# A change to a kernel

A Trainium2 kernel in raw Bass for eight cores. Each change is traced through the code before it is run; then its result is given, and at the end why.

## The inputs

From the reference program:

~~~python
kernel_name = 'mk_prb_d1_jaxref_r8_709e4a'
_drawn_inputs = setup_inputs
def setup_inputs(seed: int=0):
    np.random.seed(seed)
    _w = jnp.asarray
    def _L0_attn_setup():
        import jax, jax.numpy as jnp
        import numpy as np
        B, S, D = (4, 256, 256)
        H, HD = (16, 128)
        key = jax.random.key(seed)
        ks = jax.random.split(key, 5)
        sd = 1.0 / np.sqrt(D)
        return {'hidden_states': jax.random.normal(ks[0], (B, S, D), dtype=jnp.float32), 'Wq': jax.random.uniform(ks[1], (D, H * HD), jnp.float32, -sd, sd), 'Wk': jax.random.uniform(ks[2], (D, H * HD), jnp.float32, -sd, sd), 'Wv': jax.random.uniform(ks[3], (D, H * HD), jnp.float32, -sd, sd), 'Wo': jax.random.uniform(ks[4], (H * HD, D), jnp.float32, -sd, sd)}
    _L0_attn_in = _L0_attn_setup()
    def _L0_ffn_setup():
        import jax, jax.numpy as jnp
        import numpy as np
        HID = 256
        INTER = 1024
        NEXP = 8
        TOPK = 2
        EPS = 1e-05
        def _mock_fused_moe(x, selected_experts, routing_weights, expert_weight):
            y = jnp.einsum('bsh,hd->bsd', x, expert_weight)
            scale = routing_weights.sum(axis=-1, keepdims=True)
            return y * scale
        key = jax.random.key(seed)
        ks = jax.random.split(key, 6)
        s = lambda fan_in: 1.0 / np.sqrt(fan_in)
        return {'hidden_states': jax.random.normal(ks[0], (4, 512, HID), dtype=jnp.float32), 'gate_w': jax.random.uniform(ks[1], (HID, NEXP), jnp.float32, -s(HID), s(HID)), 'up_w': jax.random.uniform(ks[2], (HID, INTER), jnp.float32, -s(HID), s(HID)), 'down_w': jax.random.uniform(ks[3], (INTER, HID), jnp.float32, -s(INTER), s(INTER)), 'expert_weight': jax.random.normal(ks[4], (HID, HID), dtype=jnp.float32), 'ln_gamma': jnp.ones((HID,), jnp.float32), 'ln_beta': jnp.zeros((HID,), jnp.float32)}
    _L0_ffn_in = _L0_ffn_setup()
    _d = {'L0_attn_hidden_states': _L0_attn_in['hidden_states'], 'L0_attn_Wq': _L0_attn_in['Wq'], 'L0_attn_Wk': _L0_attn_in['Wk'], 'L0_attn_Wv': _L0_attn_in['Wv'], 'L0_attn_Wo': _L0_attn_in['Wo'], 'L0_ffn_gate_w': _L0_ffn_in['gate_w'], 'L0_ffn_up_w': _L0_ffn_in['up_w'], 'L0_ffn_down_w': _L0_ffn_in['down_w'], 'L0_ffn_expert_weight': _L0_ffn_in['expert_weight'], 'L0_ffn_ln_gamma': _L0_ffn_in['ln_gamma'], 'L0_ffn_ln_beta': _L0_ffn_in['ln_beta']}
    _x0 = _d['L0_attn_hidden_states']
    _d['L0_attn_hidden_states'] = jax.random.normal(jax.random.fold_in(jax.random.key(seed), 1), (4, 1024, 256), dtype=_x0.dtype)
    del _x0
    return _d
def setup_inputs(seed=0):
    import zlib
    import numpy as np
    out = dict(_drawn_inputs(seed))
    spreads = {'L0_ffn_ln_gamma': (1.0, 0.2), 'L0_ffn_ln_beta': (0.0, 0.1)}
    factors = {}
    for name, (base, spread) in spreads.items():
        noise = np.random.default_rng([zlib.crc32(name.encode()), seed]).standard_normal(out[name].shape)
        drawn = base * np.exp(spread * noise) if base else spread * noise
        out[name] = jnp.asarray(drawn.astype(out[name].dtype))
    for name, factor in factors.items():
        out[name] = (out[name] * factor).astype(out[name].dtype)
    return out
~~~

## The kernel

This version passes the check below. Parts that the changes do not touch are left out, as marked.

~~~python
from contextlib import ExitStack
import numpy as np
import concourse.bass as bass
import concourse.mybir as mybir
F32 = mybir.dt.float32
F32R = mybir.dt.float32r
I32 = mybir.dt.int32
ALU = mybir.AluOpType
ACT = mybir.ActivationFunctionType
CORES = 8
B, S, D = 4, 1024, 256
HEADS, P = 16, 128
INTER, EXPERTS = 1024, 8
BLOCK = 64
OWN = S // 2
KT = D // P
NT = S // P
QT = OWN // P
IT = INTER // P
GW = D + EXPERTS
PAIRS = HEADS // 2
SCALE = float(P) ** -0.5
EPS = 1e-5
MASKED = 1e30
RSQRT_GUESS = float(0x5F3759DF)
BANK = 512
SC = [0, 2]
OUT_BANK = 6
LAST_BANK = 0
SMALL_BANK = 2
TAIL = NT - 2
GROUP = 32
GROUPS = P // GROUP
WARM_UP = 26
HOLD = ((2, 4), (4, 4), (5, 3), (6, 1), (7, 1), (8, 1), (9, 1), (10, 1), (11, 1), (12, 1))
POOL_LO = tuple(range(TAIL))
SLOTS = QT * (QT + 1) // 2
FFN_BY = 2
PART_QK, PART_V, PART_O = (0, 1), 2, 3
EG, UP, DOWN = 4, 5, 6
PROLOGUE = [
    ("split", 0, 0, "pool"), ("norm", 0, 0, None), ("scale", 0, 0, "dve"), ("split", 4, 0, "pool"), ("scale", 0, 2, "dve"),
    ("scale", 0, 1, "act"), ("scale", 0, 3, "dve"), ("xturn", 0, 0, 4), ("xturn", 0, 1, 1), ("xturn", 0, 2, 3), ("xturn", 0, 3, 5),
    ("split", 5, 0, "pool"), ("norm", 0, 1, None), ("warm", 0, 0, 2), ("expert", 0, 0, 1), ("split", 2, 0, "pool"), ("qk", 0, 2, 5),
    ("qk", 0, 0, 3), ("warm", 0, 1, 0), ("warm", 0, 2, 1), ("scale", 0, 7, "act"), ("scale", 0, 4, "act"), ("split", 5, 1, "pool"),
    ("scale", 0, 5, "dve"), ("scale", 0, 6, "dve"), ("expert", 0, 1, 6), ("expert", 0, 2, 7), ("expert", 0, 3, 5), ("xturn", 0, 4, 4),
    ("xturn", 0, 5, 1), ("warm", 0, 3, 1), ("up", 0, 0, 7), ("split", 5, 2, "dve"), ("split", 5, 3, "dve"), ("qk", 0, 1, 4),
    ("hid", 0, 0, None), ("up", 0, 1, 1), ("up", 0, 2, 3), ("up", 0, 3, 6), ("scores", 0, 0, None), ("hid", 0, 1, None),
    ("hid", 0, 2, None), ("v", 0, 0, 7), ("hid", 0, 3, None), ("up", 1, 0, 3), ("up", 1, 1, 4), ("split", 6, 0, "pool"),
    ("split", 1, 0, "pool"), ("weights", 1, 0, None), ("exp", 0, 0, None), ("scores", 0, 1, None), ("beta", 0, 0, None), ("v", 0, 1, 5),
    ("v", 0, 2, 7), ("flip", 0, 0, None), ("flip", 0, 1, None), ("exp", 0, 1, None), ("exp", 0, 2, None), ("v", 0, 3, 4),
    ("scores", 0, 2, None), ("exp", 0, 3, None), ("hid", 1, 0, None), ("scores", 0, 3, None), ("flip", 0, 2, None), ("flip", 0, 3, None),
    ("hid", 1, 1, None), ("down", 0, 0, 6), ("down", 0, 1, 7), ("up", 1, 2, 4), ("up", 1, 3, 3), ("hid", 1, 2, None), ("hid", 1, 3, None),
    ("qk", 1, 0, 5), ("qk", 1, 1, 6), ("qk", 1, 2, 4), ("qk", 2, 0, 1), ("qk", 2, 1, 3), ("weights", 1, 1, None), ("scores", 1, 0, None),
    ("scores", 1, 1, None), ("exp", 1, 0, None), ("down", 1, 2, 7), ("exp", 1, 1, None), ("scores", 1, 2, None), ("qk", 2, 2, 6),
    ("part", 0, 0, None), ("part", 0, 1, None), ("flip", 1, 0, None), ("scores", 1, 3, None), ("flip", 1, 1, None), ("exp", 1, 2, None),
    ("flip", 1, 2, None), ("exp", 1, 3, None), ("flip", 1, 3, None), ("down", 1, 3, 5), ("scores", 2, 0, None), ("part", 0, 2, None),
    ("scores", 2, 1, None), ("weights", 2, 0, None), ("pv", 0, 0, None), ("flip", 2, 0, None), ("exp", 2, 0, None), ("part", 0, 3, None),
    ("part", 0, 4, None), ("part", 0, 5, None), ("exp", 2, 1, None), ("flip", 2, 1, None), ("pv", 0, 1, None), ("pv", 0, 2, None),
    ("qk", 3, 0, 4), ("qk", 3, 1, 3), ("qk", 3, 2, 7), ("weights", 1, 2, None), ("scores", 2, 2, None), ("scores", 2, 3, None),
    ("pv", 0, 3, None), ("exp", 2, 2, None), ("flip", 2, 2, None), ("flip", 2, 3, None), ("exp", 2, 3, None), ("fin", 0, 0, None),
]
PERIOD = [
    ("pv", -1, 5, None), ("pv", -1, 6, None), ("out", -1, 0, None), ("v", 1, 0, 1), ("part", 0, 0, None),
    ("scores", 2, 0, None), ("part", 0, 1, None), ("part", 0, 2, None), ("exp", 2, 0, None), ("scores", 2, 1, None),
    ("v", 1, 1, 3), ("flip", 2, 0, None), ("weights", 4, 0, None), ("weights", 2, 2, None), ("qk", 3, 0, 4), ("exp", 2, 1, None), ("wo", -1, 0, 7),
    ("pv", 0, 0, None), ("part", 0, 3, None), ("scores", 2, 2, None), ("qk", 3, 1, 5), ("pv", 0, 1, None), ("flip", 2, 1, None),
    ("part", 0, 4, None), ("part", 0, 5, None), ("exp", 2, 2, None), ("scores", 2, 3, None), ("fin", 0, 0, None),
    ("pv", 0, 2, None), ("flip", 2, 2, None), ("qk", 3, 2, 4), ("pv", 0, 3, None), ("exp", 2, 3, None), ("flip", 2, 3, None),
    ("pv", 0, 4, None), ("wo", -1, 1, 7), ("weights", 0, 3, None), ("add", 0, 0, None),
]
EPILOGUE = [
# ... lines 73 to 86 left out
def all_steps():
# ... lines 88 to 90 left out
    for period in range(-6, HEADS + 3):
        for kind, ahead, i, bank in PERIOD:
# ... lines 93 to 97 left out
            elif kind == "fin":
                if n < QT // 2:
                    steps.append((kind, n, i, bank))
            elif kind == "add":
                if FFN_BY <= n < FFN_BY + QT:
                    steps.append((kind, n, n - FFN_BY, bank))
# ... lines 104 to 110 left out
STEPS = all_steps()
def layer_kernel(nc, x, x_own, w, up_w, down_w, eg_w, causal, gamma, beta, out):
    with ExitStack() as ctx:
        def sb(name, shape, dt=F32):
            return ctx.enter_context(nc.sbuf_tensor(name, shape, dt))
        def sem(name):
            return ctx.enter_context(nc.semaphore(name))
        xT_hi, xT_lo = (sb(f"xT_{h}", [P, KT, S], F32R) for h in ("hi", "lo"))
        xq_eg = sb("xq_eg_or_moved0", [P, 2 * KT * (OWN + GW)], F32R)
        xq_hi, xq_lo = (xq_eg[:, a:a + KT * OWN].rearrange("p (k n) -> p k n", k=KT) for a in (0, KT * OWN))
        eg_hi, eg_lo = (xq_eg[:, a:a + KT * GW].rearrange("p (k n) -> p k n", k=KT) for a in (2 * KT * OWN, 2 * KT * OWN + KT * GW))
        qk_hi, qk_lo = (sb(f"qk_{h}", [P, 2, OWN + S], F32R) for h in ("hi", "lo"))
        v0, v1 = sb("v0", [P, 2, NT * 2 * P], F32R), sb("v1_or_hidden", [P, 2, NT * 2 * P], F32R)
        v_hi, v_lo = ([v[:, h, :].rearrange("p (t c) -> p t c", t=NT) for v in (v0, v1)] for h in (0, 1))
        hid_hi, hid_lo = v1[:, 0, :], v1[:, 1, :]
        up_pt = sb("up_or_pT", [P, 4096], F32R)
        up_hi, up_lo = (up_pt[:, a:a + KT * INTER].rearrange("p (k n) -> p k n", k=KT) for a in (0, KT * INTER))
        pT_hi, pT_lo = (up_pt[:, a:a + 3 * OWN].rearrange("p (r n) -> p r n", r=3) for a in (0, 3 * OWN))
        oT_hi, oT_lo = up_pt[:, 6 * OWN:7 * OWN], up_pt[:, 7 * OWN:8 * OWN]
        v_tail = sb("v_tail_or_eg_raw", [P, 2, 2 * 2 * P])
        SEEN = (2 + 4 + 6 + 8) * P
        prob = sb("prob_or_up_raw", [P, SEEN])
        blocks0, blocks1 = sb("blocks0_or_down_raw", [P, SEEN]), sb("blocks1_or_relu", [P, SEEN])
        w_raw = sb("w_raw_or_others", [P, 4, 512])
        w_hi, w_lo = (sb(f"w_{h}", [P, 4, 512], F32R) for h in ("hi", "lo"))
        down = sb("down_or_moved1", [P, 2 * IT * D], F32R)
        down_hi, down_lo = (down[:, a:a + IT * D].rearrange("p (i n) -> p i n", i=IT) for a in (0, IT * D))
        blocks = [blocks0, blocks1]
        moved = [xq_eg[:, 0:SEEN].bitcast(F32), down[:, 0:SEEN].bitcast(F32)]
        last_tail = blocks1[:, 0:2 * P]
        last_sum = blocks1[:, 2 * P:2 * P + D]
        relu = blocks1[:, 0:4 * 512].rearrange("p (a b) -> p a b", a=4)
        up_raw = prob[:, 0:KT * INTER].rearrange("p (k n) -> p k n", k=KT)
        down_raw, eg_raw = blocks0[:, 0:IT * D], v_tail[:, :, :].rearrange("p a b -> p (a b)")[:, 0:KT * GW]
        acc_y = sb("acc_y", [P, NT, D])
        acc, y = acc_y[:, 0:QT, :], acc_y[:, QT:NT, :]
        raw = [w_raw[:, a, :] for a in (0, 2, 1, 3)]
        others = w_raw[:, 2:4, :].rearrange("p a (b d) -> p (a b) d", b=2)
        gb = sb("gamma_beta", [P, 2, D])
        ident = sb("ident", [P, P])
        mask = sb("mask", [P, S])
        stats = sb("stats", [P, NT, 6])
        moments = sb("moments", [P, NT, 2])
        rstd, shifted, halved, tmp, tmp2 = (sb(n, [P, NT]) for n in ("rstd", "shifted_variance", "negated_half_of_it", "tmp", "tmp2"))
        guess, offset = sb("guess", [P, NT]), sb("negated_mean_by_rstd", [P, NT])
        top8, top2 = sb("top8", [P, QT, 8]), sb("top2", [P, QT])
        neg_max, prob_sum, prob_rcp = (sb(n, [P, 4 * QT]) for n in ("neg_max", "prob_sum", "prob_rcp"))
        ps = ctx.enter_context(nc.psum_tensor("ps", [P, 8 * BANK], F32))
        def bank(b, lo=0, n=BANK):
            return ps[:, b * BANK + lo:b * BANK + lo + n]
        s_own, s_others = [sem(f"x_own_loaded{i}") for i in range(2)], sem("x_others_loaded")
        s_eg, s_downraw = sem("eg_loaded"), sem("down_loaded")
        s_upraw = [sem(f"up_loaded{i}") for i in range(2)]
        s_mask, s_gb, s_out = sem("mask_loaded"), sem("gamma_beta_loaded"), sem("out_stored")
        s_first = [sem(f"first_weights_loaded{i}") for i in range(4)]
        s_raw = [sem(f"weights_loaded{i}") for i in range(4)]
        s_whi = [sem(f"weights_hi{i}") for i in range(4)]
        s_wlo = [sem(f"weights_split{i}") for i in range(4)]
        s_pool, s_dve = sem("pool_chain"), sem("vector_chain")
        s_const = sem("constants_made")
        s_moments, s_rstd, s_offset = sem("moments_made"), sem("rstd_made"), sem("offset_made")
        s_eghi, s_eglo, s_uphi, s_uplo, s_dnhi, s_dnlo = (sem(n) for n in ("eg_hi", "eg_split", "up_hi", "up_split", "down_hi", "down_split"))
        s_uplo_pool = sem("up_split_by_pool")
        s_xn, s_xn_act, s_xt, s_xthi, s_xtlo, s_xq = (sem(n) for n in ("xn_made", "xn_made_by_act", "x_turned", "xT_hi_made", "xT_lo_made", "own_moved"))
        s_ex, s_exread = sem("expert_done"), sem("expert_read")
        s_up, s_relu, s_sq, s_hhi, s_hlo = (sem(n) for n in ("up_done", "relu_made", "square_made", "hid_hi_made", "hid_lo_made"))
        s_dn, s_y, s_yn, s_fin, s_beta = (sem(n) for n in ("down_done", "y_made", "y_scaled", "ffn_added", "beta_added"))
        s_qk, s_qkhi, s_qklo = (sem(n) for n in ("qk_done", "qk_hi_made", "qk_lo_made"))
        s_v, s_vhi, s_vlo, s_vtail = (sem(n) for n in ("v_done", "v_hi_made", "v_lo_made", "v_tail_made"))
        s_sc, s_max, s_exp, s_rcp = (sem(n) for n in ("scores_done", "max_made", "exp_made", "rcp_made"))
        s_flip, s_pthi, s_ptlo, s_pv = (sem(n) for n in ("blocks_turned", "pT_hi_made", "pT_lo_made", "pv_done"))
        s_moved = [sem("blocks_moved0"), sem("blocks_moved1")]
        s_turned, s_tail = sem("last_head_turned"), sem("last_head_tail_copied")
        s_ptlo_pool = sem("pT_lo_made_by_pool")
        s_othi, s_otlo = sem("oT_hi_made"), sem("oT_lo_made")
        s_wo, s_acc = sem("wo_done"), sem("acc_added")
        s_scaled, s_acc_pool = sem("last_sum_scaled"), sem("acc_added_by_pool")
        def sc_cols(i):
            return ps[:, SC[i % 2] * BANK:SC[i % 2] * BANK + 2 * P * (i + 1)]
        def prob_at(i):
            lo = P * i * (i + 1)
            return prob[:, lo:lo + 2 * P * (i + 1)]
        def slot_of(g, t):
            return (0, 3, 5, 6)[g] + t
        def blocks_of(n, gs, t):
            tiles = blocks[n % 2][:, :].rearrange("p (b t j) -> p t b j", t=SLOTS, j=GROUP)
            return tiles[:, slice(slot_of(gs[0], t), slot_of(gs[-1], t) + 1, max(1, slot_of(gs[-1], t) - slot_of(gs[0], t))), :, :]
        def moved_of(n, kt):
            g = kt // 2
            first = slot_of(g, g)
            tile = moved[n % 2].rearrange("p (r a t j) -> p r a t j", r=2, t=SLOTS, j=GROUP)[:, kt % 2, :, first:first + QT - g, :]
            return tile.rearrange("p a t j -> p t a j")
        def move(n, m):
            a, b = divmod(m, GROUPS)
            source = blocks[n % 2][GROUP * a:GROUP * (a + 1), :].rearrange("p (r b w) -> p r b w", r=2, b=GROUPS)
            target = moved[n % 2][GROUP * b:GROUP * (b + 1), :].rearrange("p (r a w) -> p r a w", r=2, a=GROUPS)
            return target[:, :, a, :], source[:, :, b, :]
        def qk_out(h, u, parts):
            if h == 0 and u < 2:
                return parts[:, 0, OWN:OWN + S].rearrange("p (u o j) -> p u o j", o=2, j=BLOCK)[:, :, u, :]
            at = (u + 1) % 3 * OWN
            return parts[:, h % 2, at:at + OWN]
        def qk_in(h, u, b):
            return bank(b).rearrange("p (u j) -> p u j", j=BLOCK) if h == 0 and u < 2 else bank(b)
        def up_half(t, h):
            return t.rearrange("p (k n) -> p k n", k=KT)[:, :, h * 4 * P:(h + 1) * 4 * P]
        def up_cols(t, i):
            return t[:, :, i * 2 * P:(i + 1) * 2 * P]
        def x_out(i, parts):
            if i < QT:
                return parts[0][:, :, i * P:(i + 1) * P].rearrange("p k (u j) -> p k u j", j=BLOCK)
            cols = slice((i - QT) * 4 * P, (i - QT + 1) * 4 * P)
            return parts[1][:, :, cols].rearrange("p k (u o j) -> p k u o j", o=2, j=BLOCK)[:, :, :, 1, :]
        def turned(i, b):
            tiles = 1 if i < QT else 2
            return bank(b, 0, tiles * KT * P).rearrange("p (k u j) -> p k u j", k=KT, j=BLOCK)
        def v_out(p, u, parts):
            return parts[p % 2][:, 2 * u:2 * u + 2, :].rearrange("p t c -> p (t c)")
        def parts(kt, lo):
            return [t[:, kt % 3, lo:OWN] for t in (pT_hi, pT_lo)]
        def by_slot(part):
            return part.rearrange("p (t a j) -> p t a j", a=GROUPS, j=GROUP)
        def lo_by_pool(n, kt):
            return kt in POOL_LO and n < HEADS - 2
        def lo_count(n, kt):
            return sum(lo_by_pool(h, k) == lo_by_pool(n, kt) for h in range(n + 1) for k in range(TAIL) if (h, k) <= (n, kt))
        def x_tile(t):
            return acc[:, t, :] if t < QT else others[:, t - QT, :]
        def xn_tile(t):
            return y[:, t, :] if t < QT else others[:, t - QT, :]
        def made_by(kind, n, i):
            where = next(step[3] for step in STEPS if step[:3] == (kind, n, i))
            before = STEPS[:[step[:3] for step in STEPS].index((kind, n, i)) + 1]
            return where, sum(step[0] == kind and step[1] == n and step[3] == where for step in before)
        def wait_moved(engine, n):
            engine.wait_ge(s_moved[n % 2], 16 * GROUPS * GROUPS * (n // 2 + 1))
        def qk_count(n, i):
            return 3 * n + ((2, 3, 1)[i] if n == 0 else i + 1)
        def out_piece(n, i):
            if n < HEADS - 1:
                return OUT_BANK, slice(0, OWN), TAIL
            return ((OUT_BANK, slice(0, OWN // 2), TAIL // 2), (LAST_BANK, slice(OWN // 2, OWN), TAIL))[i]
        def wo_tiles(n, i):
            return (i,) if n == HEADS - 1 else (2 * i, 2 * i + 1)
        def out_parts(n, cols):
            return [slice(a, a + P) for a in (2 * P, 3 * P)] if cols.start else [cols]
        def pv_count(n, kt):
            return (TAIL + 1) * n + kt + 1
        def deviations(engine, link, ts):
            r, t, u = rstd[:, ts], tmp[:, ts], tmp2[:, ts]
            def times_sum(dst, a, c, b):
                link(engine.tensor_scalar(u, a, c, None, ALU.add))
                return engine.tensor_tensor(dst, u, b, ALU.mult)
            engine.tensor_scalar(halved[:, ts], moments[:, ts, 1], EPS, -0.5, ALU.add, ALU.mult)
            link(engine.tensor_scalar(shifted[:, ts], moments[:, ts, 1], EPS, None, ALU.add))
            link(engine.tensor_scalar(r.bitcast(I32), shifted[:, ts].bitcast(I32), -0.5, RSQRT_GUESS, ALU.mult, ALU.add))
            link(engine.tensor_tensor(t, r, halved[:, ts], ALU.mult))
            link(engine.tensor_tensor(t, t, r, ALU.mult))
            engine.tensor_scalar(halved[:, ts], halved[:, ts], 1.5 ** 3, None, ALU.mult)
            link(times_sum(shifted[:, ts], t, 5.0 / 3.0, t))
            link(times_sum(r, shifted[:, ts], 1.25, r))
            link(engine.tensor_tensor(t, r, halved[:, ts], ALU.mult))
            link(engine.tensor_tensor(t, t, r, ALU.mult))
            return times_sum(r, t, 1.5 ** 2, r)
        def deviations_by_dve(dve, link, half):
            ts = slice(half * QT, half * QT + QT)
            h, t, s, u, again, made, var = (bank(SMALL_BANK, (7 * half + n) * NT, QT) for n in range(7))
            g, s2, r = guess[:, ts], tmp[:, ts], tmp2[:, ts]
            dve.tensor_scalar(h, moments[:, ts, 1], EPS, -0.5, ALU.add, ALU.mult)
            link(dve.tensor_scalar(var, moments[:, ts, 1], EPS, None, ALU.add))
            link(dve.tensor_scalar(g.bitcast(I32), var.bitcast(I32), -0.5, RSQRT_GUESS, ALU.mult, ALU.add))
            link(dve.tensor_tensor(t, h, g, ALU.mult))
            dve.tensor_tensor(s, t, g, ALU.mult)
            link(dve.tensor_tensor(s2, t, g, ALU.mult))
            link(dve.scalar_tensor_tensor(out=u, in0=s, scalar=5.0 / 3.0, in1=s2, op0=ALU.add, op1=ALU.mult))
            link(dve.scalar_tensor_tensor(out=r, in0=u, scalar=1.25, in1=g, op0=ALU.add, op1=ALU.mult))
            link(dve.scalar_tensor_tensor(out=again, in0=h, scalar=1.5 ** 3, in1=r, op0=ALU.mult, op1=ALU.mult))
            link(dve.tensor_tensor(u, again, r, ALU.mult))
            dve.scalar_tensor_tensor(out=made, in0=u, scalar=1.5 ** 2, in1=r, op0=ALU.add, op1=ALU.mult)
            dve.scalar_tensor_tensor(out=rstd[:, ts], in0=u, scalar=1.5 ** 2, in1=r, op0=ALU.add, op1=ALU.mult).then_inc(s_rstd, 1)
            dve.wait_ge(s_rstd, half + 1)
            dve.scalar_tensor_tensor(out=offset[:, ts], in0=made, scalar=-1.0, in1=moments[:, ts, 0], op0=ALU.mult, op1=ALU.mult).then_inc(s_offset, 1)
        block = ctx.enter_context(nc.Block())
        @block.sync
        def _(sp):
            for a in range(2):
                sp.dma_start(acc[:, 2 * a:2 * a + 2, :], x_own[:, 2 * a:2 * a + 2, :]).then_inc(s_own[a], 16)
            sp.dma_start(raw[0], w[0, 0]).then_inc(s_first[0], 16)
            sp.dma_start(eg_raw, eg_w).then_inc(s_eg, 16)
            for a in range(2):
                rest = x[BLOCK:P].rearrange("p (t a) d -> p a t d", a=2)[:, a]
                sp.dma_start(others[a * BLOCK:(a + 1) * BLOCK], rest).then_inc(s_others, 16)
            sp.dma_start(up_half(prob[:, 0:KT * INTER], 0), up_half(up_w, 0)).then_inc(s_upraw[0], 16)
            sp.dma_start(raw[PART_V], w[0, PART_V]).then_inc(s_first[PART_V], 16)
            sp.dma_start(up_half(prob[:, 0:KT * INTER], 1), up_half(up_w, 1)).then_inc(s_upraw[1], 16)
            sp.dma_start(mask[:, S - 2 * P:S], causal).then_inc(s_mask, 16)
            sp.wait_ge(s_upraw[1], 16)
            sp.wait_ge(s_xtlo, QT)
            for dst, src in ((xT_hi, xq_hi), (xT_lo, xq_lo)):
                for k in range(KT):
                    own = dst[:, k, :].rearrange("p (u o j) -> p u o j", o=2, j=BLOCK)[:, :, 0, :]
                    sp.dma_start(own.bitcast(F32), src[:, k, :].rearrange("p (u j) -> p u j", j=BLOCK).bitcast(F32)).then_inc(s_xq, 16)
            sp.wait_ge(s_xt, QT + 2)
            sp.dma_start(down_raw, down_w).then_inc(s_downraw, 16)
            sp.dma_start(raw[1], w[0, 1]).then_inc(s_first[1], 16)
            sp.dma_start(raw[PART_O], w[0, PART_O]).then_inc(s_first[PART_O], 16)
            sp.dma_start(gb[:, 0, :], gamma.rearrange("(a d) -> a d", a=1).broadcast_to([P, D])).then_inc(s_gb, 16)
            sp.dma_start(gb[:, 1, :], beta.rearrange("(a d) -> a d", a=1).broadcast_to([P, D])).then_inc(s_gb, 16)
            for n in range(HEADS - 1):
                sp.wait_ge(s_flip, 4 * n + 4)
                if n == 0:
                    sp.wait_ge(s_ex, QT)
                    sp.wait_ge(s_up, 8)
                    sp.wait_ge(s_qk, 3)
                    sp.wait_ge(s_xq, 16 * 2 * KT)
                elif n == 1:
                    sp.wait_ge(s_dn, QT)
                else:
                    sp.wait_ge(s_pv, pv_count(n - 2, TAIL))
                for m in range(GROUPS * GROUPS):
                    sp.dma_start(*move(n, m)).then_inc(s_moved[n % 2], 16)
            for i in range(1, QT):
                sp.wait_ge(s_acc, 2 * (HEADS - 1) + i)
                if i == 1:
                    sp.wait_ge(s_acc_pool, 1)
                tiles = slice(0, 2) if i == 1 else slice(i, i + 1)
                sp.dma_start(out[:, tiles, :], acc[:, tiles, :]).then_inc(s_out, 16)
            sp.wait_ge(s_out, (QT - 1) * 16)
        @block.gpsimd
        def _(pool):
            links = [0]
            def link(ins, _=None):
                links[0] += 1
                ins.then_inc(s_pool, 1)
                pool.wait_ge(s_pool, links[0])
            def split_low(p, part):
                pool.wait_ge(s_whi[part], p + 1)
                low(w_lo[:, part, :], raw[part], w_hi[:, part, :]).then_inc(s_wlo[part], 1)
                next_raw(p, part)
            def next_raw(p, part):
                if p + 1 < PAIRS:
                    pool.wait_ge(s_wlo[part], p + 1)
                    pool.dma_start(raw[part], w[p + 1, part]).then_inc(s_raw[part], 16)
            def low(dst, raw, high):
                return pool.tensor_tensor(dst, raw, high.bitcast(F32), ALU.subtract)
            link(pool.memset(ident[:, :], 0.0))
            pool.affine_select(out=ident[:, :], in_=ident[:, :], compare_op=ALU.not_equal, fill=1.0, base=0,
                               pattern=[[-1, P]], channel_multiplier=1).then_inc(s_const, 1)
            link(pool.memset(mask[:, 0:S - 2 * P], 0.0))
            eg_flat = [t[:, :, :].rearrange("p k n -> p (k n)") for t in (eg_hi, eg_lo)]
            down_flat = [t[:, :, :].rearrange("p i n -> p (i n)") for t in (down_hi, down_lo)]
            for kind, n, i, where in STEPS:
                if kind == "split":
                    if n in (*PART_QK, PART_V, PART_O):
                        if where == "pool":
# ... lines 366 to 370 left out
                    elif n == EG:
                        pool.wait_ge(s_xn, sum(step[0] == "scale" and step[2] < QT and step[3] == "dve" for step in STEPS))
                        pool.wait_ge(s_eghi, 1)
                        low(eg_flat[1], eg_raw, eg_flat[0]).then_inc(s_eglo, 1)
# ... lines 375 to 380 left out
                elif kind == "hid":
                    j, cols = 4 * n + i, slice(i * 512, (i + 1) * 512)
                    pool.wait_ge(s_hhi, j + 1)
                    low(hid_lo[:, cols], relu[:, 2 + j % 2, :], hid_hi[:, cols]).then_inc(s_hlo, 1)
# ... lines 385 to 391 left out
                elif kind == "fin" and n == QT // 2 - 1:
                    pool.wait_ge(s_moments, 3)
                    deviations(pool, link, slice(0, QT)).then_inc(s_rstd, 1)
                elif kind == "wo" and (n, i) == (HEADS - 1, 0):
                    pool.wait_ge(s_acc, 2 * n - 1)
                    pool.wait_ge(s_scaled, 1)
                    pool.tensor_tensor(acc[:, 0, :], acc[:, 0, :], last_sum, ALU.add).then_inc(s_acc_pool, 1)
                elif kind == "beta":
                    pool.wait_ge(s_gb, 32)
                    pool.wait_ge(s_xt, QT)
                    for t in range(QT):
                        pool.tensor_tensor(acc[:, t, :], acc[:, t, :], gb[:, 1, :], ALU.add).then_inc(s_beta, 1)
        @block.tensor
        def _(pe):
            free = {}
            def take(*banks):
                for b in banks:
                    if b in free:
                        pe.wait_ge(*free[b])
            def three(dst, w_parts, m_parts, first, final):
                for i, (a, c) in enumerate(((0, 1), (1, 0), (0, 0))):
                    mm = pe.matmul(dst, w_parts[a], m_parts[c], start=first and i == 0, stop=final and i == 2)
                return mm
            def half_x(k, o):
                return [t[:, k, :].rearrange("p (u o j) -> p u o j", o=2, j=BLOCK)[:, :, o, :] for t in (xT_hi, xT_lo)]
            pe.wait_ge(s_const, 1)
            for _ in range(WARM_UP):
                pe.transpose(bank(0, 0, P), ident[:, :], ident[:, :])
            for links, turnings in HOLD:
                pe.wait_ge(s_dve, links)
                for _ in range(turnings):
                    pe.transpose(bank(0, 0, P), ident[:, :], ident[:, :])
            for kind, n, i, where in STEPS:
# ... lines 425 to 427 left out
                elif kind == "xturn":
                    take(where)
                    tiles = (i,) if i < QT else (2 * i - QT, 2 * i - QT + 1)
                    for a, t in enumerate(tiles):
                        by, count = made_by("scale", 0, t)
                        pe.wait_ge(s_xn if by == "dve" else s_xn_act, count)
                        for k in range(KT):
# ... lines 435 to 453 left out
                elif kind == "v":
# ... lines 455 to 459 left out
                    for a in range(2):
                        t = 2 * i + a
                        for k in range(KT):
                            cols = slice(k * 2 * P, (k + 1) * 2 * P)
                            mm = three(bank(where, a * 2 * P, 2 * P), (xT_hi[:, k, t * P:(t + 1) * P], xT_lo[:, k, t * P:(t + 1) * P]),
                                       (w_hi[:, PART_V, cols], w_lo[:, PART_V, cols]), k == 0, k == KT - 1)
# ... lines 466 to 476 left out
                elif kind == "up":
                    take(where)
                    by, count = made_by("split", UP, i)
                    pe.wait_ge(s_uplo if by == "dve" else s_uplo_pool, count)
                    pe.wait_ge(s_xtlo, 2 * n + 2)
                    for a in range(2):
                        cols = slice((2 * i + a) * P, (2 * i + a + 1) * P)
                        for k in range(KT):
                            mm = three(bank(where, a * 2 * P, 2 * P), (up_hi[:, k, cols], up_lo[:, k, cols]),
# ... lines 486 to 499 left out
                elif kind == "scores":
                    pe.wait_ge(s_qklo, 3 * n + 3)
                    here = (SC[i % 2], SC[i % 2] + 1) if i >= 2 else (SC[i % 2],)
                    take(*here)
                    q = slice(i * P, (i + 1) * P)
                    width = 2 * P * (i + 1)
                    for lo in range(0, width, BANK):
                        hi = min(width, lo + BANK)
                        ks = slice(OWN + lo, OWN + hi)
                        mm = three(sc_cols(i)[:, lo:hi], (qk_hi[:, n % 2, q], qk_lo[:, n % 2, q]), (qk_hi[:, n % 2, ks], qk_lo[:, n % 2, ks]), True, True)
                    mm.then_inc(s_sc, 1)
# ... lines 511 to 524 left out
                elif kind == "pv":
                    h = slice((n % 2) * P, (n % 2 + 1) * P)
                    last = n == HEADS - 1
                    if i == 0:
# ... lines 529 to 554 left out
                elif kind == "wo":
# ... lines 556 to 561 left out
                    for a, t in enumerate(wo_tiles(n, i)):
                        cols = slice((n % 2) * D, (n % 2 + 1) * D)
                        mm = three(bank(where, a * D, D), (oT_hi[:, t * P:(t + 1) * P], oT_lo[:, t * P:(t + 1) * P]),
                                   (w_hi[:, PART_O, cols], w_lo[:, PART_O, cols]), True, True)
# ... lines 566 to 568 left out
        def _(act):
            def hi(dst, src, scale=1.0):
                return act.activation(dst, src, ACT.Copy, scale=scale)
            for kind, n, i, where in STEPS:
                if kind == "split":
                    if n == EG:
                        act.wait_ge(s_eg, 16)
                        hi(eg_hi[:, :, :].rearrange("p k n -> p (k n)"), eg_raw).then_inc(s_eghi, 1)
                    elif n == UP:
                        act.wait_ge(s_upraw[i // 2], 16)
                        hi(up_cols(up_hi, i), up_cols(up_raw, i)).then_inc(s_uphi, 1)
                    elif n == DOWN:
                        act.wait_ge(s_downraw, 16)
                        hi(down_hi[:, :, :], down_raw.rearrange("p (i n) -> p i n", i=IT)).then_inc(s_dnhi, 1)
                    else:
                        act.wait_ge(s_first[n], 16)
                        hi(w_hi[:, n, :], raw[n]).then_inc(s_whi[n], 1)
                elif kind == "weights":
                    if n == 0:
                        act.wait_ge(s_first[i], 16)
                    else:
                        act.wait_ge(s_raw[i], 16 * n)
                        if i in PART_QK:
                            act.wait_ge(s_qk, 3 * (2 * (n - 1) + i) + 3)
                        elif i == PART_V:
                            act.wait_ge(s_v, 4 * n)
                        else:
                            act.wait_ge(s_wo, 4 * n)
                    hi(w_hi[:, i, :], raw[i]).then_inc(s_whi[i], 1)
                elif kind == "xturn":
                    act.wait_ge(s_xt, i + 1)
                    hi(x_out(i, (xq_hi, xT_hi)), turned(i, where)).then_inc(s_xthi, 1)
                elif kind == "scale" and where == "act":
                    act.wait_ge(s_offset, i // QT + 1)
                    act.activation(xn_tile(i), x_tile(i), ACT.Identity, bias=offset[:, i:i + 1], scale=rstd[:, i:i + 1]).then_inc(s_xn_act, 1)
                elif kind == "qk":
                    act.wait_ge(s_qk, qk_count(n, i))
                    hi(qk_out(n, i, qk_hi), qk_in(n, i, where), -SCALE if i == 2 else 1.0).then_inc(s_qkhi, 1)
                elif kind == "v":
                    act.wait_ge(s_v, 4 * n + i + 1)
                    if n == 1:
                        act.wait_ge(s_dn, QT)
                    if i < 3:
                        hi(v_out(n, i, v_hi), bank(where)).then_inc(s_vhi, 1)
                    else:
                        if n == 0:
                            act.wait_ge(s_eglo, 1)
                        hi(v_tail[:, n % 2, :], bank(where)).then_inc(s_vtail, 1)
                elif kind == "up":
                    j = 4 * n + i
                    act.wait_ge(s_up, j + 1)
                    if j >= 2:
                        act.wait_ge(s_sq, j - 1)
                    act.activation(relu[:, j % 2, :], bank(where), ACT.Relu).then_inc(s_relu, 1)
                elif kind == "hid":
                    j = 4 * n + i
                    act.wait_ge(s_sq, j + 1)
                    if n == 1:
                        act.wait_ge(s_dn, 2)
                    hi(hid_hi[:, i * 512:(i + 1) * 512], relu[:, 2 + j % 2, :]).then_inc(s_hhi, 1)
                elif kind == "exp":
                    act.wait_ge(s_max, 4 * n + i + 1)
                    if n == 0 and i == 0:
                        for by, made in (("dve", s_uplo), ("pool", s_uplo_pool)):
                            done = [step for step in STEPS if step[:2] == ("split", UP) and step[3] == by]
                            if done:
                                act.wait_ge(made, len(done))
                    if n > 0:
                        act.wait_ge(s_flip, 4 * (n - 1) + i + 1)
                    at = 4 * (n % 4) + i
                    act.activation(prob_at(i), sc_cols(i), ACT.Exp, bias=neg_max[:, at:at + 1], scale=-1.0,
                                   accum_out=prob_sum[:, at:at + 1]).then_inc(s_exp, 1)
                elif kind == "part":
# ... lines 642 to 644 left out
                        wait_moved(act, n)
                    if n == 0 and i == 0:
                        act.wait_ge(s_up, 8)
                    if i == TAIL:
                        wait_moved(act, n - 2)
                        hi(last_tail, bank(where, 0, 2 * P)).then_inc(s_tail, 1)
                        continue
                    if TAIL * n + i >= 3:
                        act.wait_ge(s_pv, pv_count(*divmod(TAIL * n + i - 3, TAIL)))
                    lo = P * (i // 2)
                    if n == HEADS - 1:
                        hi(parts(i, lo)[0], bank(where, lo, OWN - lo)).then_inc(s_pthi, 1)
                    else:
                        hi(by_slot(parts(i, lo)[0]), moved_of(n, i)).then_inc(s_pthi, 1)
                elif kind == "out":
                    b, cols, done = out_piece(n, i)
                    act.wait_ge(s_pv, pv_count(n, done))
                    hi(oT_hi[:, cols], bank(b)[:, cols]).then_inc(s_othi, 1)
                elif kind == "wo" and (n, i) == (HEADS - 1, 0):
                    act.wait_ge(s_rcp, n + 1)
                    act.wait_ge(s_wo, 2 * n + 1)
                    at = 4 * (n % 4)
                    hi(last_sum, bank(where, 0, D), prob_rcp[:, at:at + 1]).then_inc(s_scaled, 1)
        @block.vector
        def _(dve):
            links = [0]
            def link(ins):
                links[0] += 1
                ins.then_inc(s_dve, 1)
                dve.wait_ge(s_dve, links[0])
            def statistics(src, t):
                links[0] += 1
                dve.bn_stats(stats[:, t, :], src).then_inc(s_dve, 1)
            def take_moments(first, last):
                dve.wait_ge(s_dve, links[0])
                for t in range(first, last):
                    ins = dve.bn_aggr(moments[:, t, :], stats[:, t, :])
                ins.then_inc(s_moments, 1)
            for kind, n, i, where in STEPS:
                if kind == "norm":
                    for t in range(i * QT, i * QT + QT):
                        if t < QT:
                            dve.wait_ge(s_own[t // 2], 16)
                        elif t == QT:
                            dve.wait_ge(s_others, 2 * 16)
                        statistics(x_tile(t), t)
                    take_moments(i * QT, i * QT + QT)
                    dve.wait_ge(s_moments, i + 1)
                    deviations_by_dve(dve, link, i)
                elif kind == "scale" and where == "dve":
                    dve.tensor_scalar(xn_tile(i), x_tile(i), moments[:, i, 0:1], rstd[:, i:i + 1], ALU.subtract, ALU.mult).then_inc(s_xn, 1)
                elif kind == "split" and where == "dve":
                    if n == UP:
                        dve.wait_ge(s_uphi, i + 1)
                        dve.tensor_tensor(up_cols(up_lo, i), up_cols(up_raw, i), up_cols(up_hi, i).bitcast(F32), ALU.subtract).then_inc(s_uplo, 1)
                    elif n == EG:
                        dve.wait_ge(s_eghi, 1)
                        dve.tensor_tensor(eg_lo[:, :, :].rearrange("p k n -> p (k n)"), eg_raw, eg_hi[:, :, :].rearrange("p k n -> p (k n)").bitcast(F32),
                                          ALU.subtract).then_inc(s_eglo, 1)
                    else:
                        dve.wait_ge(s_whi[n], 1)
                        dve.tensor_tensor(w_lo[:, n, :], raw[n], w_hi[:, n, :].bitcast(F32), ALU.subtract).then_inc(s_wlo[n], 1)
                elif kind == "xturn":
                    dve.wait_ge(s_xthi, i + 1)
                    dve.tensor_tensor(x_out(i, (xq_lo, xT_lo)), turned(i, where),
                                      x_out(i, (xq_hi, xT_hi)).bitcast(F32), ALU.subtract).then_inc(s_xtlo, 1)
                elif kind == "qk":
                    dve.wait_ge(s_qkhi, qk_count(n, i))
                    h = qk_out(n, i, qk_hi).bitcast(F32)
                    if i == 2:
                        ins = dve.scalar_tensor_tensor(out=qk_out(n, i, qk_lo), in0=bank(where), scalar=-SCALE, in1=h, op0=ALU.mult, op1=ALU.subtract)
                    else:
                        ins = dve.tensor_tensor(qk_out(n, i, qk_lo), qk_in(n, i, where), h, ALU.subtract)
                    ins.then_inc(s_qklo, 1)
                elif kind == "v":
# ... lines 720 to 726 left out
                elif kind == "up":
                    j = 4 * n + i
                    dve.wait_ge(s_relu, j + 1)
                    if j >= 2:
                        dve.wait_ge(s_hlo, j - 1)
                    dve.scalar_tensor_tensor(out=relu[:, 2 + j % 2, :], in0=bank(where), scalar=0.0, in1=relu[:, j % 2, :], op0=ALU.max, op1=ALU.mult).then_inc(s_sq, 1)
                elif kind == "down":
                    if i == 0:
                        dve.wait_ge(s_exread, QT)
                        link(dve.tensor_tensor(top2[:, :], top8[:, :, 0], top8[:, :, 1], ALU.add))
                    dve.wait_ge(s_dn, i + 1)
                    dve.scalar_tensor_tensor(out=y[:, i, :], in0=y[:, i, :], scalar=top2[:, i:i + 1], in1=bank(where, 0, D),
                                             op0=ALU.mult, op1=ALU.add).then_inc(s_y, 1)
                elif kind == "fin":
                    dve.wait_ge(s_y, QT)
                    for t in (2 * n, 2 * n + 1):
                        statistics(y[:, t, :], t)
                    if n == QT // 2 - 1:
                        take_moments(0, QT)
                elif kind == "add":
                    dve.wait_ge(s_rstd, 3)
                    dve.scalar_tensor_tensor(out=y[:, i, :], in0=y[:, i, :], scalar=moments[:, i, 0:1], in1=gb[:, 0, :],
                                             op0=ALU.subtract, op1=ALU.mult).then_inc(s_yn, 1)
                    dve.wait_ge(s_yn, i + 1)
                    dve.wait_ge(s_acc, 2 * n)
                    dve.scalar_tensor_tensor(out=acc[:, i, :], in0=y[:, i, :], scalar=rstd[:, i:i + 1], in1=acc[:, i, :],
                                             op0=ALU.mult, op1=ALU.add).then_inc(s_fin, 1)
                elif kind == "scores":
                    dve.wait_ge(s_sc, 4 * n + i + 1)
# ... lines 756 to 758 left out
                    at = 4 * (n % 4) + i
                    dve.tensor_tensor_reduce(out=sc_cols(i), in0=sc_cols(i), in1=mask[:, S - 2 * P * (i + 1):S], scale=1.0, scalar=MASKED,
                                             op0=ALU.add, op1=ALU.min, accum_out=neg_max[:, at:at + 1]).then_inc(s_max, 1)
                elif kind == "flip":
                    dve.wait_ge(s_exp, 4 * n + i + 1)
# ... lines 764 to 781 left out
                elif kind == "out":
                    four = slice(4 * (n % 4), 4 * (n % 4) + 4)
                    b, cols, _ = out_piece(n, i)
                    for part in out_parts(n, cols):
# ... lines 786 to 789 left out
                elif kind == "wo" and (n, i) != (HEADS - 1, 0):
# ... lines 791 to 798 left out
                    for a, t in enumerate(wo_tiles(n, i)):
                        at = 4 * (n % 4) + t
                        ins = dve.scalar_tensor_tensor(out=acc[:, t, :], in0=bank(where, a * D, D), scalar=prob_rcp[:, at:at + 1],
                                                       in1=acc[:, t, :], op0=ALU.mult, op1=ALU.add)
                    ins.then_inc(s_acc, 1)
def causal_mask(parity):
    mask = np.zeros((2, BLOCK, 2, 2, BLOCK), np.float32)
    mask[0, :, 1] = MASKED
    for a in range(2):
        mask[a, :, a, 0, :][np.triu_indices(BLOCK, 1)] = MASKED
        if parity == 0:
            mask[a, :, a, 1, :] = MASKED
    return mask.reshape(P, 2 * P)
def build_program(nc, shapes):
    args = [nc.dram_tensor(name, shape, F32, kind="ExternalInput").ap() for name, shape in shapes]
    out = nc.dram_tensor("out", (P, QT, D), F32, kind="ExternalOutput").ap()
    layer_kernel(nc, *args, out)
def kernel(L0_attn_hidden_states, L0_attn_Wq, L0_attn_Wk, L0_attn_Wv, L0_attn_Wo, L0_ffn_gate_w, L0_ffn_up_w, L0_ffn_down_w,
           L0_ffn_expert_weight, L0_ffn_ln_gamma, L0_ffn_ln_beta):
    import concourse.bacc as bacc
    from concourse.bass_utils import run_bass_kernel_spmd
    def rows(a):
        return np.asarray(a).reshape(-1, P, a.shape[1]).transpose(1, 0, 2)
    def by_head(a):
        return rows(a).reshape(P, KT, HEADS, P).transpose(2, 0, 1, 3)
# ... lines 824 to 831 left out
    }
    x = np.asarray(L0_attn_hidden_states).reshape(B, NT, 2, BLOCK, D)
    in_maps = []
    for core in range(CORES):
        batch, parity = divmod(core, 2)
        mine = x[batch, :, ::-1] if parity else x[batch]
        in_maps.append({
            "x": np.ascontiguousarray(mine.reshape(NT, P, D).transpose(1, 0, 2)),
            "x_own": np.ascontiguousarray(mine[:, 0].reshape(QT, P, D).transpose(1, 0, 2)),
            **shared, "causal": causal_mask(parity), "gamma": np.asarray(L0_ffn_ln_gamma), "beta": np.asarray(L0_ffn_ln_beta),
# ... lines 842 to 844 left out
    results = run_bass_kernel_spmd(nc, in_maps, core_ids=list(range(CORES))).results
    full = np.empty((B, NT, 2, BLOCK, D), np.float32)
    for core in range(CORES):
        batch, parity = divmod(core, 2)
        full[batch, :, parity] = results[core]["out"].transpose(1, 0, 2).reshape(NT, BLOCK, D)
    return full.reshape(B, S, D)
~~~

## The check

Each version is built for the chip and then run in the instruction-level simulator with its race detector on. The run must end, and the outputs must be finite and agree with the reference within bounds. A version can fail by a data race, a semaphore race, a deadlock, NaN or inf, wrong values, a read of memory that it has not written, or a refusal by the build. The simulator fills memory that was never written with NaN and refuses most reads of bytes that still belong to an earlier tile.

## Change 1, to the kernel above

~~~diff
--- before.py
+++ after.py
@@ -1,4 +1,5 @@
 from contextlib import ExitStack
+import math
 import numpy as np
 import concourse.bass as bass
 import concourse.mybir as mybir
@@ -31,15 +32,16 @@
 TAIL = NT - 2
 GROUP = 32
 GROUPS = P // GROUP
+LN_SCALE = 2.0 ** -46
 WARM_UP = 26
-HOLD = ((2, 4), (4, 4), (5, 3), (6, 1), (7, 1), (8, 1), (9, 1), (10, 1), (11, 1), (12, 1))
+HOLD = ((2, 4), (4, 4), (5, 4), (6, 2), (7, 1))
 POOL_LO = tuple(range(TAIL))
 SLOTS = QT * (QT + 1) // 2
 FFN_BY = 2
 PART_QK, PART_V, PART_O = (0, 1), 2, 3
 EG, UP, DOWN = 4, 5, 6
 PROLOGUE = [
-    ("split", 0, 0, "pool"), ("norm", 0, 0, None), ("scale", 0, 0, "dve"), ("split", 4, 0, "pool"), ("scale", 0, 2, "dve"),
+    ("norm", 0, 0, None), ("split", 0, 0, "pool"), ("scale", 0, 0, "dve"), ("split", 4, 0, "pool"), ("scale", 0, 2, "dve"),
     ("scale", 0, 1, "act"), ("scale", 0, 3, "dve"), ("xturn", 0, 0, 4), ("xturn", 0, 1, 1), ("xturn", 0, 2, 3), ("xturn", 0, 3, 5),
     ("split", 5, 0, "pool"), ("norm", 0, 1, None), ("warm", 0, 0, 2), ("expert", 0, 0, 1), ("split", 2, 0, "pool"), ("qk", 0, 2, 5),
     ("qk", 0, 0, 3), ("warm", 0, 1, 0), ("warm", 0, 2, 1), ("scale", 0, 7, "act"), ("scale", 0, 4, "act"), ("split", 5, 1, "pool"),
@@ -152,6 +154,7 @@
         stats = sb("stats", [P, NT, 6])
         moments = sb("moments", [P, NT, 2])
         rstd, shifted, halved, tmp, tmp2 = (sb(n, [P, NT]) for n in ("rstd", "shifted_variance", "negated_half_of_it", "tmp", "tmp2"))
+        root_bias = sb("biases_of_log_and_exp", [P, 2])
         guess, offset = sb("guess", [P, NT]), sb("negated_mean_by_rstd", [P, NT])
         top8, top2 = sb("top8", [P, QT, 8]), sb("top2", [P, QT])
         neg_max, prob_sum, prob_rcp = (sb(n, [P, 4 * QT]) for n in ("neg_max", "prob_sum", "prob_rcp"))
@@ -168,6 +171,7 @@
         s_wlo = [sem(f"weights_split{i}") for i in range(4)]
         s_pool, s_dve = sem("pool_chain"), sem("vector_chain")
         s_const = sem("constants_made")
+        s_bias, s_root = sem("root_biases_made"), sem("first_root_by_act")
         s_moments, s_rstd, s_offset = sem("moments_made"), sem("rstd_made"), sem("offset_made")
         s_eghi, s_eglo, s_uphi, s_uplo, s_dnhi, s_dnlo = (sem(n) for n in ("eg_hi", "eg_split", "up_hi", "up_split", "down_hi", "down_split"))
         s_uplo_pool = sem("up_split_by_pool")
@@ -272,6 +276,20 @@
             link(engine.tensor_tensor(t, r, halved[:, ts], ALU.mult))
             link(engine.tensor_tensor(t, t, r, ALU.mult))
             return times_sum(r, t, 1.5 ** 2, r)
+        def own_log():
+            return bank(SMALL_BANK, 4 * NT, QT), guess[:, 0:QT]
+        def own_deviations(dve, link):
+            ts = slice(0, QT)
+            h, t, s, made = (bank(SMALL_BANK, n * NT, QT) for n in range(4))
+            g = own_log()[1]
+            link(dve.tensor_scalar(h, moments[:, ts, 1], EPS, -0.5, ALU.add, ALU.mult))
+            dve.wait_ge(s_root, 2)
+            link(dve.tensor_tensor(t, h, g, ALU.mult))
+            link(dve.tensor_tensor(s, t, g, ALU.mult))
+            dve.scalar_tensor_tensor(out=made, in0=s, scalar=1.5, in1=g, op0=ALU.add, op1=ALU.mult)
+            dve.scalar_tensor_tensor(out=rstd[:, ts], in0=s, scalar=1.5, in1=g, op0=ALU.add, op1=ALU.mult).then_inc(s_rstd, 1)
+            dve.wait_ge(s_rstd, 1)
+            dve.scalar_tensor_tensor(out=offset[:, ts], in0=made, scalar=-1.0, in1=moments[:, ts, 0], op0=ALU.mult, op1=ALU.mult).then_inc(s_offset, 1)
         def deviations_by_dve(dve, link, half):
             ts = slice(half * QT, half * QT + QT)
             h, t, s, u, again, made, var = (bank(SMALL_BANK, (7 * half + n) * NT, QT) for n in range(7))
@@ -598,6 +616,13 @@
                 elif kind == "xturn":
                     act.wait_ge(s_xt, i + 1)
                     hi(x_out(i, (xq_hi, xT_hi)), turned(i, where)).then_inc(s_xthi, 1)
+                elif (kind, i) == ("norm", 0):
+                    log, root = own_log()
+                    act.wait_ge(s_bias, 2)
+                    act.wait_ge(s_moments, 1)
+                    act.activation(log, moments[:, 0:QT, 1], ACT.Ln, bias=root_bias[:, 0:1], scale=LN_SCALE).then_inc(s_root, 1)
+                    act.wait_ge(s_root, 1)
+                    act.activation(root, log, ACT.Exp, bias=root_bias[:, 1:2], scale=-0.5).then_inc(s_root, 1)
                 elif kind == "scale" and where == "act":
                     act.wait_ge(s_offset, i // QT + 1)
                     act.activation(xn_tile(i), x_tile(i), ACT.Identity, bias=offset[:, i:i + 1], scale=rstd[:, i:i + 1]).then_inc(s_xn_act, 1)
@@ -668,6 +693,8 @@
         @block.vector
         def _(dve):
             links = [0]
+            dve.memset(root_bias[:, 0:1], EPS * LN_SCALE).then_inc(s_bias, 1)
+            dve.memset(root_bias[:, 1:2], 0.5 * math.log(LN_SCALE)).then_inc(s_bias, 1)
             def link(ins):
                 links[0] += 1
                 ins.then_inc(s_dve, 1)
@@ -690,7 +717,10 @@
                         statistics(x_tile(t), t)
                     take_moments(i * QT, i * QT + QT)
                     dve.wait_ge(s_moments, i + 1)
-                    deviations_by_dve(dve, link, i)
+                    if i == 0:
+                        own_deviations(dve, link)
+                    else:
+                        deviations_by_dve(dve, link, i)
                 elif kind == "scale" and where == "dve":
                     dve.tensor_scalar(xn_tile(i), x_tile(i), moments[:, i, 0:1], rstd[:, i:i + 1], ALU.subtract, ALU.mult).then_inc(s_xn, 1)
                 elif kind == "split" and where == "dve":
~~~

### Trace

1. The diff, hunk by hunk.
- `import math`: a host-side name.
- `LN_SCALE = 2.0 ** -46`; `HOLD` shrinks to five entries, thresholds 2, 4, 5, 6, 7 on `s_dve`.
- `PROLOGUE`: `("norm", 0, 0, None)` moves ahead of `("split", 0, 0, "pool")`.
- `root_bias`: new SBUF tensor [128, 2] F32, 8 bytes per partition.
- `s_bias`, `s_root`: two new semaphores.
- `own_log`: PSUM bank 2 columns 32..35, and `guess[:, 0:4]`. `own_deviations`: bank 2 columns 0..3, 8..11, 16..19, 24..27, and `rstd`, `offset`.
- ACT gains a `norm` branch with Ln, then Exp.
- DVE gains two memsets of `root_bias`.
- DVE calls `own_deviations` for half 0.

2. `HOLD` counts. The PE waits on `s_dve`. The four `statistics` calls make it 4. `own_deviations` links `h`, `t` and `s`, giving 5, 6, 7. The old body made eight links, reaching 12. The last new threshold is 7, so every wait is met before later steps. The transposes write bank 0, which these DVE lines do not touch. Counts agree.

3. Does the moved step make a cycle? ACT walks `STEPS` and now meets `norm` first: it waits for `s_bias` 2 and `s_moments` 1. DVE issues both memsets before its loop, then the statistics and `bn_aggr`, which wait only on input loads. DVE then waits for `s_root` 2, which ACT supplies with no further wait on DVE. ACT's `split` follows; Pool's split needs `s_whi`, which arrives later but does arrive. Pool and PE show no printed `norm` handler. No cycle appears in the printed lines.

4. Semaphore values. `s_bias` has two DVE increments and one wait for both. `s_root` goes to 1 after Ln; ACT waits for 1 before issuing Exp; Exp makes it 2; DVE waits for 2. No wait has alternative incrementers. `s_rstd` becomes 1 here, 2 in `deviations_by_dve` for half 1 (`half + 1` = 2), and 3 in Pool. `s_offset` is 1 then 2, matching `i // QT + 1`. All consistent.

5. Arithmetic. Ln gives ln((v + EPS)·2^-46), since the bias is `EPS * LN_SCALE`, about 1.4e-19, a normal fp32 number. Exp gives exp(-0.5·ln(...) + 0.5·ln 2^-46) = (v + EPS)^-0.5 · 2^23 · 2^-23. That is the reciprocal root. Then h = -(v + EPS)/2, t = h·g, s = t·g, near -0.5, and (s + 1.5)·g is one Newton step. `offset` is -mean·rstd. For v near 1 the log is about -31.9, and the relative error of the guess is squared by the Newton step. The values hold.

6. Operand rules. The Trainium skill states that a VectorE instruction may take at most one tensor input from PSUM. `t` reads `h` (PSUM) and `g` (SBUF `guess`); `s` reads `t` and `g`; `made` and `rstd` read `s` and `g`; `offset` reads `made` and `moments`. One PSUM input each. ACT reads `moments[:, 0:QT, 1]` from SBUF and writes fp32 to PSUM, then reads it into `guess`. The biases are [128, 1] SBUF pointers. All legal.

7. First writers. `root_bias` is written by the memsets before `s_bias` 2. `log` is written before `s_root` 1, `guess[:, 0:4]` before `s_root` 2. `made` is written on DVE before the `rstd` instruction that increments `s_rstd`, and the skill describes that queue as strict FIFO. The DVE `scale` reads `rstd` after the `s_rstd` wait. Later, half 1 uses `guess[:, 4:8]` and bank 2 from column 56. No unwritten read turns up.

8. Can two engines be in bank 2 at the same time? The DVE lines after the moments are:
`dve.wait_ge(s_moments, i + 1)` with i = 0, then `link(dve.tensor_scalar(h, moments[:, ts, 1], ...))`, a write of bank 2 columns 0..3 on all 128 partitions.
The ACT lines are:
`act.wait_ge(s_bias, 2)`, `act.wait_ge(s_moments, 1)`, then `act.activation(log, ...)`, a write of bank 2 columns 32..35 on all 128 partitions.
Both engines are released by the same increment, `s_moments` 1. The bytes differ: 0..15 against 128..143 of the bank's 2048.

9. Does any later wait order them? `dve.wait_ge(s_root, 2)` stands after the `h` instruction, so it orders `t` and what follows behind ACT, but not `h`. The link on `h` increments `s_dve`, and ACT never waits on `s_dve`. `s_bias` was incremented earlier, before the statistics. So the `h` write is unordered with the Ln write, and with the Exp read of `log` in the same bank as well.

10. Is that a fault although the columns differ? The skill's PSUM page says any two engines among TensorE, ScalarE and VectorE in one bank and quadrant collide, reads and writes alike, and that disjoint columns of one bank still collide. It asks for guarding by bank and quadrant, not by address. All four quadrants are shared here. A PSUM bank conflict counts as a data race in the check.

11. The remaining bank 2 uses: `t`, `s`, `made` and the `offset` read all follow `s_root` 2, when both ACT instructions have completed. Half 1 on DVE comes later, with no ACT access to bank 2 in the printed `norm` branch. The `warm` step's handler is among the left-out lines and is not judged; it stands after both norms in the order.

12. Weighing. Counts, algebra, operands and initial writes all close. One access pair stays open: the DVE write of `h` against ACT's Ln and Exp in bank 2, both started by `s_moments` 1 with no edge between them. The missing edge exists on every schedule; actual overlap in cycles depends on timing, and a detector that compares only bytes would not report it. The forecast is a data race in the form of a PSUM bank conflict on bank 2.

Verdict before the run: it fails with a data race (chance of passing: 35 in 100).

### Result

The version failed with a data race.

~~~text
PsumBankConflict: PSUM bank conflict (core 0): Activation WRITE(ps) and the earlier DVE WRITE(ps) both use PSUM bank 2, partitions 0-31, and nothing orders them: the earlier instruction is DVE instruction #11 and engine Activation is only synchronized with DVE instructions through #10.
Prior Instruction I-3946 : DVE TensorScalarPtr wait:S[moments_made]>=1 out=[dt.float32@ps_set+1024:[[4096, 128], [1, 4]]] in=[dt.float32@moments_set+1:[[16, 128], [2, 4]], 0.00001, -0.5] op0=AluOpType.add reverse0=False op1=AluOpType.mult reverse1=False apply_transpose=False is_tensor_scalar_addr=False is_scalar_tensor_tensor=False is_tensor_tensor_scan=False negate_second_output=False  update:S[vector_chain]++1
Current Instruction I-3155 : ACT Activation wait:S[moments_made]>=1 out=[dt.float32@ps_set+1056:[[4096, 128], [1, 4]]] in=[dt.float32@moments_set+1:[[16, 128], [2, 4]], dt.float32@biases_of_log_and_exp_set:[[2, 128], [1, 1]], 0.000000000000014210854715202004, 0] func=ActivationFunctionType.Ln  update:S[first_root_by_act]++1
~~~

## Trying a fix

Steps 8 and 9 found this. DVE instruction #11 is the `h` write (`ps_set+1024`, columns 0..3), Activation's is Ln into `log` (`ps_set+1056`, columns 32..35). Both wait for `moments_made` 1. Moving `h` to SBUF frees bank 2 without delaying either engine.

~~~diff
--- before.py
+++ after.py
@@ -281,5 +281,6 @@
         def own_deviations(dve, link):
             ts = slice(0, QT)
-            h, t, s, made = (bank(SMALL_BANK, n * NT, QT) for n in range(4))
+            h = halved[:, ts]
+            t, s, made = (bank(SMALL_BANK, n * NT, QT) for n in range(1, 4))
             g = own_log()[1]
             link(dve.tensor_scalar(h, moments[:, ts, 1], EPS, -0.5, ALU.add, ALU.mult))
~~~

With `h` in `halved`, DVE first touches bank 2 at `t`, after `s_root` 2, so Ln and Exp have completed. Links and `HOLD` counts stay as they were, and no space is added. Pool rewrites `halved` only after `s_moments` 3, which follows the read by `t`. The remaining risks are the left-out `warm` lines and the accuracy of Ln and Exp, hidden until now. Chance of passing: 88 in 100.

The patched version passed the check.

The run confirms that the patched version passes the check; it was not run on a chip. The patch cures the fault: DVE has no bank 2 access before its wait for `s_root` 2. No wait is added, and ACT's Ln and Exp remain. The pass bears out the open point on accuracy. "frees bank 2" holds only up to `t`: `t`, `s` and `made` still lie there.

## Why change 1 failed

The deciding rule is on the Trainium skill's PSUM page: engines are kept apart by bank and quadrant, and different columns do not help. Before the change DVE alone computed the half-0 roots in bank 2, so the rule between engines did not apply among those accesses.

A chip could be harmed too. That page measures status 1004 and mostly dropped ACT or DVE writes on overlap. Whether these two short instructions overlap there is not run.

The trace in hindsight. The forecast was right, and steps 8 to 10 decided it. The failing run confirms the write pair. The code leaves the `h` write unordered with Exp's read of `log` too, though the message does not name that pair; the patched version removes both by taking `h` out of the bank.

Step 3 is false in "which wait only on input loads": `take_moments` also has `dve.wait_ge(s_dve, links[0])`, value 4, met by DVE's own `bn_stats`, so no cycle follows.

Step 11 is incomplete in "The remaining bank 2 uses": `sc_cols(i)` for i = 1 and 3 also takes in bank 2, written by the PE and DVE and read by ACT's `exp`.

Step 11 left `warm` open because its lines are left out; the patched version's run reported no conflict there.

To carry over. When part of a one-engine computation in a PSUM bank is given to a second engine, check by bank and quadrant, not column, that every access of the first engine is ordered with it, including instructions issued before the wait for the second engine's result.
